# A change to a kernel

A Trainium2 kernel in raw Bass. Each change is traced through the code before it is run; then its result is given, and at the end why.

## The inputs

From the reference program:

~~~python
kernel_name = 'mk_seq_preln_d1_jaxref_r8_a8cc95'
~~~

The reference program's inputs, by name, type and shape:

~~~text
L0_attn_x: float32 [1, 2048, 256]
L0_attn_w_qkv: float32 [384, 256]
L0_attn_w_proj: float32 [256, 256]
L0_attn_q_gain: float32 [16]
L0_ffn_w_router: float32 [256, 8]
L0_ffn_w1: float32 [8, 256, 176]
L0_ffn_w2: float32 [8, 176, 256]
L0_ffn_w3: float32 [8, 256, 176]
L0_ffn_ws1: float32 [256, 352]
L0_ffn_ws2: float32 [352, 256]
L0_ffn_ws3: float32 [256, 352]
~~~

## The kernel

This version passes the check below. Parts that the changes do not touch are left out, as marked.

~~~python
from contextlib import ExitStack
import numpy as np
import concourse.bass as bass
from concourse import mybir
ALU = mybir.AluOpType
ACT = mybir.ActivationFunctionType
AX = mybir.AxisListType.X
F32 = mybir.dt.float32
F32R = mybir.dt.float32r
BF16 = mybir.dt.bfloat16
I32 = mybir.dt.int32
P = 128
T = 2048
D = 256
KD = D // P
NT = T // P
CH = 512
TPC = CH // P
NC = T // CH
NH, NKV, HD = 16, 4, 16
HPG = NH // NKV
QKV = (NH + 2 * NKV) * HD
HS = HPG + 1
SLOT = 64
PAIRS = HPG // 2
VW = 32
GROUP = 128
E, F, FS = 8, 176, 352
FH = F // 2
UP = 2 * F
SH = -(-FS // P)
FLAT = NC * SH
# ... lines 33 to 40 stand in the diff
LN_EPS = 1e-05
SCALE = HD ** -0.5
SMALL_STEPS = 11
EXP_LOW, EXP_HIGH = -80.0, 70.0
NPB = 4
NSB = 3
LAG = 2
UNITS = [(j, kt) for j in range(NC) for kt in range(TPC * (j + 1))]
NU = len(UNITS)
LAST_OF = [max(u for u, (c, _) in enumerate(UNITS) if c == j) for j in range(NC)]
ROUNDS = NC
QKD = (HS + 1) * HD
HI, LO = 0, 1
Q_PARTS, K_PARTS = (HI, LO, HI), (HI, HI, LO)
MOVES = 2 * len(Q_PARTS) + len(K_PARTS)
K_BY_ACT = 2
# ... lines 57 to 66 left out
FIRST_GROUP = {
    7: [("round", 0, 2)], 8: [("out", 0, 0)], 12: [("out", 0, 1)], 14: [("round", 0, 3)],
    24: [("out", 0, 2)], **{30 + 2 * r: [("round", 1, r)] for r in range(ROUNDS)}, NU - 1: [("weights",)],
}
MID_GROUP = {1: [("out", 1, 3)], 4: [("out", 0, 0)], 12: [("out", 0, 1)], 24: [("out", 0, 2)], **NEXT_ROUNDS}
LAST_GROUP = {
    1: [("out", 1, 3)], 4: [("out", 0, 0)], 5: [("step", 0, 0)], 6: [("step", 1, 0)], 8: [("step", 2, 0)],
    9: [("step", 3, 0)], 12: [("out", 0, 1)], 14: [("step", 4, 0)], 15: [("step", 5, 0)], 16: [("step", 0, 1)],
    17: [("step", 1, 1)], 18: [("step", 6, 0)], 19: [("step", 2, 1)], 20: [("step", 3, 1)], 22: [("step", 7, 0)],
    24: [("out", 0, 2)], 26: [("step", 4, 1)], 27: [("step", 5, 1)], 28: [("step", 0, 2)], 29: [("step", 1, 2)],
    30: [("step", 6, 1)], 31: [("step", 2, 2)], 32: [("step", 3, 2)], 34: [("step", 7, 1)], 37: [("step", 4, 2)],
}
STEPS = 8
AFTER = {
    (0, 0): [("out", 0, 3), ("step", 5, 2)], (1, 0): [("step", 6, 2), ("step", 0, 3), ("step", 1, 3)],
    (2, 0): [("step", 2, 3)], (2, 1): [("step", 3, 3)], (3, 0): [("step", 7, 2)],
    (5, 0): [("step", 4, 3), ("step", 5, 3)], (6, 0): [("step", 6, 3)], (7, 1): [("step", 7, 3)],
# ... lines 84 to 86 left out
X_FIRST = 2
X_MID = X_FIRST + uses(FIRST_GROUP)
X_LAST = X_MID + (NKV - 2) * uses(MID_GROUP)
def round_use(g, c):
    if g == 0 and c < X_FIRST:
        return c + 1
    schedule, base = (FIRST_GROUP, X_FIRST) if g < 2 else (MID_GROUP, X_MID + (g - 2) * uses(MID_GROUP))
    before = [v for u in sorted(schedule) for v in schedule[u]]
    return base + before.index(("round", min(g, 1), c)) + 1
# ... lines 96 to 110 left out
def build(nc, x, w_qkv, w_proj, q_gain, w_router, w1, w2, w3, ws1, ws2, ws3, rope_cos, rope_sin, out):
    x_t = x.rearrange("a (t p) d -> (a p) t d", p=P)
    out_t = out.rearrange("a (t p) d -> (a p) t d", p=P)
    with ExitStack() as ctx:
        def sb(name, shape, dt, where=ctx):
            return where.enter_context(nc.sbuf_tensor(name, shape, dt))
        def sem(name):
            return ctx.enter_context(nc.semaphore(name))
# ... lines 119 to 122 left out
        before_b = sb("before_b", [P, P], BF16)
        ones_b = sb("ones_b", [P, P], BF16)
        levels = sb("levels", [P, NT], F32)
        numbers = sb("numbers", [P, TILES], F32)
        bases = sb("bases", [P, E], F32)
        wpT = sb("wpT", [P, KD, D], F32R)
        wr_f = sb("wr_f", [P, KD, E], F32)
        wr = sb("wr", [P, KD, 2, E], F32R)
        stats = sb("stats", [P, NT, 6], F32)
        y_scale = sb("y_scale", [P, NT], F32)
        sc = sb("sc", [P, 4, TPC, E], F32)
        sel_b = sb("sel_b", [P, TPC + 1, E], BF16)
        choice = sb("choice", [P, 2, TPC, E], F32)
        picked = sb("picked", [P, 2, TPC, E], F32)
        cw = sb("cw", [P, 3, TPC], F32)
# ... lines 138 to 143 stand in the diff
        tile_r = sb("tile_r", [P, TILES], I32)
        mv = sb("mv", [P, NT, 2], F32)
        sm = sb("sm", [P, 5, NT * HS], F32)
        x_aff = sb("x_aff", [P, 2, NT], F32)
        y_sb = sb("y_sb", [P, NT, D], F32)
        v_sb = sb("v_sb", [P, NT, VW], F32)
        o_sb = sb("o_sb", [P, CH], F32)
        rec = sb("rec", [P, TPC, HPG], F32)
        attn = ExitStack()
        prob = sb("prob", [P, NPB, HPG, CH], F32, attn)
        qk = sb("qk", [P, 2, PAIRS + 1, T], F32R, attn)
        attn.close()
        w2_parts = sb("w2_parts", [P, 2, E, 2, D], F32R)
        sil = sb("sil", [P, 2, CH], F32)
        hid = sb("hid", [P, 2, CH], F32)
        hid_hi = sb("hid_hi", [P, 2, CH], F32R)
        hid_lo = sb("hid_lo", [P, 2, CH], F32R)
        tail = ExitStack()
        xs_3 = sb("xs_3", [P, 2, TPC, ROW], F32, tail)
# ... lines 163 to 168 left out
        sb("hold_xs_3", [P, 2 * TPC * ROW - 8 * P * KD], F32, last)
# ... lines 170 to 172 left out
        xs_0 = sb("xs_0", [P, 2, TPC, ROW], F32, last)
        cmp_ = sb("cmp_", [P, 2, TPC, E, E], F32, last)
        xs_1 = sb("xs_1", [P, 2, TPC, ROW], F32, last)
        last.close()
        moe = ExitStack()
        xg = sb("xg", [P, NXG, ROW], F32, moe)
# ... lines 179 to 184 left out
        sb("hold_parity", [P, (PAIRS + 1) * T], F32)
        prep = ExitStack()
        qkv = sb("qkv", [P, NT, QKV], F32, prep)
        over = ExitStack()
        x_sb = sb("x_sb", [P, NT, D], F32, over)
        over.close()
        qT = sb("qT", [P, 2, T], F32R, prep)
        wk_a = sb("wk_a", [P, NT, HS, HD], F32, prep)
        wk_b = sb("wk_b", [P, NT, HS + 1, HD], F32, prep)
        wk_c = sb("wk_c", [P, NT, HS, HD], F32, prep)
        part1 = sb("part1", [P, QKV * D // P], BF16, prep)
        part2 = sb("part2", [P, QKV * D // P + QKV * D // P // GROUP], BF16, prep)
        xT_hi = sb("xT_hi", [P, 2, KD, CH], F32R, prep)
        xT_lo = sb("xT_lo", [P, 2, KD, CH], F32R, prep)
        tern = sb("tern", [P, 2, 3, D], BF16, prep)
        wload = sb("wload", [P, 2, 3, D], F32, prep)
        wb_proj = sb("wb_proj", [P, 2 * D], BF16, prep)
        cos_sb = sb("cos_sb", [P, NT, HD], F32, prep)
        sin_sb = sb("sin_sb", [P, NT, HD], F32, prep)
        gain = sb("gain", [P, NH], F32, prep)
        shift = sb("shift", [P, NH], F32, prep)
        small_w = sb("small_w", [P, 3, NH], F32, prep)
        shift_rows = sb("shift_rows", [P, NH, HD], F32, prep)
# ... lines 208 to 214 stand in the diff
        over_x2.close()
        x2T = sb("x2T", [P, NC, 2, KD, CH], F32R)
        w13_hi = sb("w13_hi", [P, KD, E, UP], F32R)
        w13_lo = sb("w13_lo", [P, KD, E, UP], F32R)
        ws_hi = sb("ws_hi", [P, KD, 2, FS], F32R)
        ws_lo = sb("ws_lo", [P, KD, 2, FS], F32R)
        ws2_hi = sb("ws2_hi", [P, SH, D], F32R)
        ws2_lo = sb("ws2_lo", [P, SH, D], F32R)
        stage = sb("stage", [P, NST, PIECE_COLS], F32)
        x2T_hi, x2T_lo = ([x2T[:, NC - 1 - j, h] for j in range(NC)] for h in range(2))
        ps = ctx.enter_context(nc.psum_tensor("ps", [P, 8, CH], F32))
        O_BANK, X_BANK = 6, 7
        xb = ps[:, X_BANK, :].bitcast(BF16)
        ld_w = [sem("ld_w_qkv"), sem("ld_w_proj")]
        ld_x = [sem(f"ld_x{c}") for c in range(NC)]
# ... lines 230 to 233 left out
        consts = sem("consts")
# ... lines 235 to 256 left out
        ld_first_k = [sem(f"ld_first_k{c}") for c in range(K_BY_ACT)]
        x_full = sem("x_full")
        x_free = sem("x_free")
        v_ready = sem("v_ready")
        s_ready = sem("s_ready")
        exp_done = sem("exp_done")
        mask_done = sem("mask_done")
        pv_done = sem("pv_done")
        o_copied = sem("o_copied")
        piece_hi = sem("piece_hi")
        piece_done = sem("piece_done")
        yT_hi_ready = sem("yT_hi_ready")
        x2_ready = sem("x2_ready")
        x2T_hi_ready = sem("x2T_hi_ready")
        logit_ready = sem("logit_ready")
        score_ready = sem("score_ready")
        sel_ready = sem("sel_ready")
        slots_ready = sem("slots_ready")
        ids_ready = sem("ids_ready")
        zeroed = sem("zeroed")
        copied_pool = sem("copied_pool")
        copied_act = sem("copied_act")
        padded = sem("padded")
        sent = [sem(f"sent{j}") for j in range(NC)]
        h1_ready = sem("h1_ready")
        h3_ready = sem("h3_ready")
        sil_ready = sem("sil_ready")
        hid_ready = sem("hid_ready")
        hid_hi_ready = sem("hid_hi_ready")
# ... lines 286 to 291 stand in the diff
        xt_psum = sem("xt_psum")
        xt_hi_ready = sem("xt_hi_ready")
        xt_lo_ready = sem("xt_lo_ready")
        up_psum = sem("up_psum")
        sil2_ready = sem("sil2_ready")
        hid2_ready = sem("hid2_ready")
        ht_psum = sem("ht_psum")
        ht_hi_ready = sem("ht_hi_ready")
        ht_lo_ready = sem("ht_lo_ready")
        y_psum = sem("y_psum")
        yl_ready = sem("yl_ready")
        yo_ready = sem("yo_ready")
        landed = [sem(f"landed{i}") for i in range(NYO)]
# ... lines 305 to 311 stand in the diff
            for n, part in enumerate(Q_PARTS):
                if part == want:
                    queue.dma_start(qk_f[n:P:4, (g + 1) % 2, hf, cs],
                                    qT_f[2 * HD * hf:2 * HD * (hf + 1), part, cs]).then_inc(done, 16)
        def move_k(queue, g, c, want, done):
            cs = slice(c * CH, (c + 1) * CH)
            for n, part in enumerate(K_PARTS):
                if part == want:
                    queue.dma_start(qk_f[n:P:4, (g + 1) % 2, PAIRS, cs], qT_f[HPG * HD:QKD, part, cs]).then_inc(done, 16)
        def step_use(n, j):
            return X_LAST + ORDER.index(("step", n, j)) + 1
        def bank_of(use):
            after_attention = use - X_LAST - len(ORDER) + uses(AFTER)
            return O_BANK if after_attention > 1 and after_attention % 2 == 0 else X_BANK
        def line(ap):
            return ap.rearrange("p t h d -> p (t h d)")
# ... lines 328 to 332 left out
        def piece_parts(n):
            buf = stage[:, n % NST, :]
            kind, *at = PIECES[n]
            if kind == "shared":
                k, = at
                return [(buf[:, 0:2 * FS].rearrange("p (w f) -> p w f", w=2), ws_hi[:, k], ws_lo[:, k])]
            if kind == "shared down":
# ... lines 340 to 342 left out
            if kind == "up":
# ... lines 344 to 355 left out
        def _(sp):
            sp.dma_start(x_sb[:, 0:TPC, :], x_t[:, 0:TPC, :]).then_inc(ld_x[0], 16)
            sp.dma_start(wload[:, 0, :, :], w_qkv.rearrange("(r p) d -> p r d", p=P)).then_inc(ld_w[0], 16)
            for c in range(1, NC):
                sp.dma_start(x_sb[:, TPC * c:TPC * (c + 1), :], x_t[:, TPC * c:TPC * (c + 1), :]).then_inc(ld_x[c], 16)
            sp.dma_start(gain[:], q_gain.partition_broadcast(P)).then_inc(ld_small, 16)
            sp.dma_start(wr_f[:], w_router.rearrange("(k p) e -> p k e", p=P)).then_inc(ld_small, 16)
            sp.dma_start(cos_sb[:], rope_cos.rearrange("(t p) d -> p t d", p=P)).then_inc(ld_small, 16)
            sp.dma_start(sin_sb[:], rope_sin.rearrange("(t p) d -> p t d", p=P)).then_inc(ld_small, 16)
            sp.dma_start(wload[:, 1, 0:2, :], w_proj.rearrange("(r p) d -> p r d", p=P)).then_inc(ld_w[1], 16)
            def move_shifts(g):
                for hf in range(2):
                    half, row = divmod((2 * g + hf) * 2 * HD, P)
                    sp.dma_start(qk_f[3:P:4, (g + 1) % 2, hf, :].rearrange("p (a c) -> p a c", c=P),
                                 shT_f[row:row + 2 * HD, half, :].unsqueeze(1).broadcast_to([2 * HD, T // P, P])
                                 ).then_inc(ld_qk[0], 16)
            def move(g, c):
                if g == 0 and c == 0:
                    move_shifts(g)
                for want, ready, at in ((HI, hi_taken, NC * g + c + 1), (LO, x_free, round_use(g, c))):
                    sp.wait_ge(ready, at)
                    for hf in range(2):
                        move_q(sp, g, c, hf, want, ld_qk[c])
                    if g > 0 or c >= K_BY_ACT:
# ... lines 380 to 407 stand in the diff
            sp.dma_start(res[:], x_t[:, 0:TPC, :]).then_inc(ld_res, 16)
            sp.wait_ge(x_free, X_LAST)
            for c in range(NC):
                sp.wait_ge(ld_qk[c], moved(NKV - 1, c))
            for n, (kind, *at) in enumerate(PIECES):
                if n >= NST:
                    sp.wait_ge(piece_done, n - NST + 1)
                buf, done = stage[:, n % NST, :], ld_stage[n % NST]
                if kind == "shared":
                    k, = at
                    for w, src in enumerate((ws1, ws3)):
                        sp.dma_start(buf[:, w * FS:(w + 1) * FS], src[k * P:(k + 1) * P, :]).then_inc(done, 16)
                elif kind == "shared down":
                    for m in range(SH):
                        r = shared_rows(m)
                        sp.dma_start(buf[0:r, m * D:(m + 1) * D], ws2[m * P:m * P + r, :]).then_inc(done, 16)
                elif kind == "up":
                    w, k, half = at
                    sp.dma_start(buf[:, 0:E // 2 * F].rearrange("p (e f) -> p e f", f=F),
                                 (w1, w3)[w][half * E // 2:(half + 1) * E // 2, k * P:(k + 1) * P, :].rearrange(
                                     "e d f -> d e f")).then_inc(done, 16)
                else:
                    h, pair = at
                    sp.dma_start(buf[0:FH, 0:2 * D].rearrange("p (e d) -> p e d", d=D),
                                 w2[2 * pair:2 * pair + 2, h * FH:(h + 1) * FH, :].rearrange("e f d -> f e d")
                                 ).then_inc(done, 16)
                if n in RES_AFTER:
# ... lines 435 to 441 stand in the diff
                row = nc.sync.value_load(tile_r[0:1, i:i + 1], min_val=0, max_val=ROWS - P)
                if i >= NXG:
                    last_use = i - NXG
                    sp.wait_ge(landed[last_use % NYO], 16 * (last_use // NYO + 1))
                sp.dma_start(xg[:, i % NXG, :], rows_d[bass.ds(row, P), :]).then_inc(ld_xg[i % NXG], 16)
            for b in range(NYO):
                sp.wait_ge(landed[b], 16 * len(range(b, TILES, NYO)))
            for c in range(NC):
                for w in range(2):
                    sp.dma_start(yfin[:, c, w], pair_d[w * T + c * CH:w * T + (c + 1) * CH, :].rearrange(
                        "(t p) d -> p t d", p=P)).then_inc(ld_fin[c], 16)
            for c in range(NC):
                sp.wait_ge(fin_ready, c + 1)
                sp.dma_start(out_t[:, c * TPC:(c + 1) * TPC, :], y_sb[:, c * TPC:(c + 1) * TPC, :]).then_inc(st_out, 16)
            sp.wait_ge(st_out, 16 * NC)
        @block.gpsimd
        def _(pool):
            nc.gpsimd.memset(ident[:], 0.0).then_inc(consts, 1)
            nc.gpsimd.memset(ident_b[:], 0.0).then_inc(consts, 1)
            for t in (below, upto, before_b, ones_b):
                nc.gpsimd.memset(t[:], 1.0).then_inc(consts, 1)
            for t in (v_sb, sel_b, pads, shift_rows):
                nc.gpsimd.memset(t[:], 0.0).then_inc(consts, 1)
            pool.wait_ge(consts, 10)
            nc.gpsimd.memset(v_sb[:, :, HD:HD + 1], 1.0).then_inc(consts, 1)
            for t in (ident, ident_b):
                nc.gpsimd.affine_select(out=t[:], in_=t[:], compare_op=ALU.not_equal, fill=1.0, base=0,
                                        pattern=[[-1, P]], channel_multiplier=1).then_inc(consts, 1)
            for t, keep in ((below, ALU.is_gt), (upto, ALU.is_ge)):
                nc.gpsimd.affine_select(out=t[:], in_=t[:], compare_op=keep, fill=0.0, base=0,
                                        pattern=[[1, E], [-1, E]], channel_multiplier=0).then_inc(consts, 1)
# ... lines 473 to 480 stand in the diff
                pool.wait_ge(consts, numbered + 3)
                numbered += 2
            assert numbered == CONSTS - 2
            nc.gpsimd.tensor_copy(reach[:], bases[:]).then_inc(consts, 1)
            pool.wait_ge(ld_small, 64)
            steps = {"n": 0}
            def small(ins):
                steps["n"] += 1
                ins.then_inc(small_done, 1)
                pool.wait_ge(small_done, steps["n"])
            G = nc.gpsimd
            bound, minus, over = small_w[:, 0, :], small_w[:, 1, :], small_w[:, 2, :]
            small(G.tensor_scalar(bound, gain[:], float(HD), 0.0, ALU.mult, ALU.max))
            small(G.tensor_scalar(minus, gain[:], -float(HD), 0.0, ALU.mult, ALU.max))
            small(G.tensor_tensor(bound, bound, minus, ALU.add))
            small(G.tensor_scalar(over, bound, -2.0, (EXP_HIGH - EXP_LOW) / SCALE, ALU.mult, ALU.add))
            small(G.tensor_scalar(over, over, 0.0, -1.0, ALU.max, ALU.mult))
            small(G.tensor_scalar(over, over, EXP_HIGH / SCALE, 0.0, ALU.add, ALU.max))
# ... lines 499 to 507 left out
            for c in range(1, NC):
                for t in range(TPC * c, TPC * (c + 1)):
                    ins = nc.gpsimd.tensor_scalar(x_sb[:, t, :], x_sb[:, t, :], x_aff[:, 0, t:t + 1],
                                                  x_aff[:, 1, t:t + 1], ALU.mult, ALU.add)
                ins.then_inc(xn_ready, 1)
            def mask(g, u):
                pool.wait_ge(exp_done, NSB + 2 * NU * g + 2 * (u + 1))
# ... lines 515 to 517 left out
                nc.gpsimd.affine_select(out=t, in_=t, compare_op=ALU.is_ge, fill=0.0, base=0,
                                        pattern=[[0, HPG], [1, P]], channel_multiplier=-1).then_inc(mask_done, 1)
            def low_piece(n):
                pool.wait_ge(piece_hi, n + 1)
                for src, hi, lo in piece_parts(n):
                    ins = nc.gpsimd.tensor_tensor(lo, src, hi.bitcast(F32), ALU.subtract)
                ins.then_inc(piece_done, 1)
            with pool.Fori(0, NKV - 1) as g:
                for u in range(NU):
                    if on_diagonal(u):
                        mask(g, u)
            def number_rows(j):
                if j == 2:
                    pool.wait_ge(sent[0], 16 * 2 * TPC)
                if j == 0:
                    pool.wait_ge(x_full, step_use(0, 0))
                nc.gpsimd.iota(xs_of[j][:, :, :, ID].bitcast(I32), pattern=[[T, 2], [P, TPC]], base=j * CH,
                               channel_multiplier=1).then_inc(ids_ready, 1)
            def second_copy(j):
                pool.wait_ge(x2_ready, j + 1)
# ... lines 538 to 544 stand in the diff
                    else:
                        pool.wait_ge(copied_act, j - 1)
                    pool.wait_ge(slots_ready, j + 1)
                for t in range(2 * part, 2 * part + 2):
                    for w in range(2):
                        nc.gpsimd.indirect_dma_start(
                            out=rows_d, out_offset=bass.IndirectOffsetOnAxis(ap=slots[:, j % 2, w, t:t + 1], axis=0),
                            in_=xs_of[j][:, w, t, :], in_offset=None).then_inc(sent[j], 16)
            for u in range(NU):
                if on_diagonal(u):
                    mask(NKV - 1, u)
                for n in LOW_PIECES.get(u, ()):
                    if n == 5:
                        send_rows(0, 0)
                        send_rows(0, 1)
                        second_copy(1)
# ... lines 561 to 602 left out
            for i in range(TILES):
                pool.wait_ge(yo_ready, i + 1)
                nc.gpsimd.indirect_dma_start(
                    out=pair_d, out_offset=bass.IndirectOffsetOnAxis(ap=xg[:, i % NXG, ID:ID + 1].bitcast(I32), axis=0),
                    in_=yo[:, i % NYO, :], in_offset=None).then_inc(landed[i % NYO], 16)
        @block.scalar
        def _(act):
# ... lines 610 to 649 left out
            def exps(g, u):
                c0 = first_col(u)
                for hf in range(2):
                    n = 2 * u + hf
                    act.wait_ge(s_ready, 2 * NU * g + n + 1)
                    if hf == 0:
                        act.wait_ge(pv_done, NU * g + u + 1)
# ... lines 657 to 674 left out
            def steps(events):
                for kind, *args in events:
                    if kind == "step" and args[0] in (0, 1, 4, 5):
                        high_part(*args)
            for u in range(NU):
# ... lines 680 to 682 left out
            with act.Fori(1, NKV - 1) as g:
                for u in range(NU):
                    exps(g, u)
            for u in range(NU):
# ... lines 687 to 701 left out
            act.wait_ge(pv_done, NPB + NU * NKV)
# ... lines 703 to 739 left out
            for i in range(TILES + 2):
                if i < TILES:
                    tile_silu(i)
                if 1 <= i <= TILES:
                    tile_hidden_high(i - 1)
                if i + 2 < TILES:
# ... lines 746 to 749 left out
        def _(dve):
            chain = {"n": 0, "base": 0}
            def link(ins):
                chain["n"] += 1
                ins.then_inc(vseq, 1)
                dve.wait_ge(vseq, chain["base"] + chain["n"])
            def looped(turn, per_turn):
                chain["before"] = chain["base"] + chain["n"]
                chain["base"], chain["n"] = chain["before"] + turn * per_turn, 0
            def loop_ends(turns, per_turn):
                assert chain["n"] == per_turn, (chain["n"], per_turn)
                chain["base"], chain["n"] = chain["before"] + turns * per_turn, 0
            V = nc.vector
            def rsqrt(n, src, mult, eps):
                a, i, y, t = (sm[:, q, 0:n] for q in (0, 1, 3, 2))
                link(V.tensor_scalar(a, src, mult, eps, ALU.mult, ALU.add))
                link(V.tensor_single_scalar(i.bitcast(I32), a.bitcast(I32), 1, ALU.logical_shift_right))
                link(V.tensor_scalar(y.bitcast(I32), i.bitcast(I32), -1.0, float(0x5f3759df), ALU.mult, ALU.add))
                for _ in range(3):
                    link(V.tensor_tensor(t, y, y, ALU.mult))
                    link(V.scalar_tensor_tensor(t, t, -0.5, a, ALU.mult, ALU.mult))
                    link(V.scalar_tensor_tensor(y, t, 1.5, y, ALU.add, ALU.mult))
# ... lines 772 to 776 left out
            def group_scales(n, rows):
# ... lines 778 to 782 left out
                link(V.tensor_reduce(total, mag.rearrange("p (g c) -> p g c", g=gr), AX, ALU.add))
                link(V.tensor_single_scalar(scale_b, total, 1.0 / GROUP, ALU.mult))
                link(V.tensor_single_scalar(scale_b, scale_b, FLOOR, ALU.max))
                V.tensor_copy(scale_f, scale_b)
                link(V.tensor_single_scalar(low, scale_b, 257.0 / 512.0, ALU.mult))
            def ternary(n, rows):
# ... lines 789 to 794 left out
                for g in range(gr):
                    c = slice(g * GROUP, (g + 1) * GROUP)
                    ins = V.scalar_tensor_tensor(val[:, c], mag[:, c], low[:, g:g + 1], sign[:, c], ALU.is_gt, ALU.mult)
                link(ins)
                for g in range(gr):
                    c = slice(g * GROUP, (g + 1) * GROUP)
                    ins = V.scalar_tensor_tensor(diff[:, c], val[:, c], scale_f[:, g:g + 1], wb[:, c], ALU.mult,
                                                 ALU.subtract)
                link(ins)
                V.tensor_tensor(wt, wb, diff, ALU.add).then_inc(tern_ready, 1)
# ... lines 805 to 810 left out
            def affine_x(c0, c1):
# ... lines 812 to 817 left out
                ins = V.scalar_tensor_tensor(x_aff[:, 1, t0:t1], mv[:, t0:t1, 0], -1.0, rs, ALU.mult, ALU.mult)
# ... lines 819 to 833 left out
            def columns_qk(g, t0, t1):
                q = qkv[:, t0:t1, bass.ds(g * HPG * HD, HPG * HD)].rearrange("p t (h d) -> p t h d", d=HD)
                return q, qkv[:, t0:t1, bass.ds(g * HD + NH * HD, HD)]
            def squares_qk(g, t0, t1):
# ... lines 838 to 840 left out
                V.tensor_tensor(a[:, :, 0:HPG, :], q, q, ALU.mult)
                link(V.tensor_tensor(a[:, :, HPG, :], k, k, ALU.mult))
                link(V.tensor_reduce(sm[:, 4, 0:nt * HS], a.rearrange("p t h d -> p (t h) d"), AX, ALU.add))
            def scale_qk(g, t0, t1):
# ... lines 845 to 848 left out
                gq = gain[:, bass.ds(g * HPG, HPG)].unsqueeze(1).broadcast_to([P, nt, HPG])
                link(V.tensor_tensor(rs[:, :, 0:HPG], rs[:, :, 0:HPG], gq, ALU.mult))
                V.tensor_tensor(b[:, :, 0:HPG, :], q, rs[:, :, 0:HPG].unsqueeze(3).broadcast_to([P, nt, HPG, HD]),
                                ALU.mult)
                link(V.tensor_tensor(b[:, :, HPG, :], k, rs[:, :, HPG:HS].broadcast_to([P, nt, HD]), ALU.mult))
# ... lines 854 to 856 left out
            def rotate(t0, t1):
# ... lines 858 to 860 left out
                cos = cos_sb[:, t0:t1].unsqueeze(2).broadcast_to([P, nt, HS, HD])
                V.tensor_tensor(a, b[:, :, 0:HS], cos, ALU.mult)
                for to, frm in ((0, half), (half, 0)):
                    sin = sin_sb[:, t0:t1, to:to + half].unsqueeze(2).broadcast_to([P, nt, HS, half])
                    ins = V.tensor_tensor(c[:, :, :, to:to + half], b[:, :, 0:HS, frm:frm + half], sin, ALU.mult)
                link(ins)
                V.tensor_tensor(flat(b[:, :, 0:HPG]), flat(a[:, :, 0:HPG]), flat(c[:, :, 0:HPG]), ALU.add)
                twice = lambda ap: ap[:, :, HPG, :].unsqueeze(2).broadcast_to([P, nt, 2, HD])
                link(V.tensor_tensor(b[:, :, HPG:, :], twice(a), twice(c), ALU.add))
                dve.sem_inc(rot_ready, 1)
            xuse = {"base": 0, "n": 0}
            def next_use():
                xuse["n"] += 1
                dve.wait_ge(x_full, xuse["base"] + xuse["n"])
# ... lines 875 to 884 left out
            def values(g):
                dve.wait_ge(pv_done, NPB + NU * g)
                V.tensor_copy(v_sb[:, :, 0:HD], qkv[:, :, bass.ds(g * HD + (NH + NKV) * HD, HD)]
                              ).then_inc(v_ready, 1)
            def copy_output(g, j):
                dve.wait_ge(pv_done, NPB + NU * g + LAST_OF[j] + 1)
                V.tensor_copy(o_sb[:], ps[:, O_BANK, :]).then_inc(o_copied, 1)
            def take_output(g, j):
# ... lines 893 to 895 left out
                for t in range(TPC):
                    ins = V.tensor_tensor(
                        y_sb[:, TPC * j + t, bass.ds(g * HPG * HD, HPG * HD)].rearrange("p (h d) -> p h d", d=HD),
                        o[:, t, :, 0:HD], rec[:, t, :].unsqueeze(2).broadcast_to([P, HPG, HD]), ALU.mult)
# ... lines 900 to 903 left out
            dve.wait_ge(consts, CONSTS)
# ... lines 905 to 919 left out
            dve.wait_ge(qkv_ready, NT)
            values(0)
            take_round(0, 1)
            squares_qk(0, 2 * TPC, NT)
            copy_output(0, 0)
            scale_qk(0, 2 * TPC, NT)
# ... lines 926 to 928 left out
            rotate(3 * TPC, NT)
            output(0, 1)
            take_round(0, 3)
            norm_qk(1, 0, NT)
            output(0, NC - 2)
            rotate(0, NT)
# ... lines 935 to 944 left out
            with dve.Fori(1, NKV - 1) as g:
                looped(g - 1, PER_GROUP)
                xuse["base"], xuse["n"] = X_MID + (g - 1) * uses(MID_GROUP), 0
                take_output(g - 1, NC - 1)
                output(g, 0)
                norm_qk(g + 1, 0, NT)
                output(g, 1)
                rotate(0, NT)
# ... lines 953 to 959 left out
            xuse["base"], xuse["n"] = X_LAST, 0
# ... lines 961 to 977 left out
            def rms_scale(j):
                ms = sm[:, 4, 0:TPC]
                link(V.tensor_tensor(ms, mv[:, RMS, 0], mv[:, RMS, 0], ALU.mult))
                link(V.tensor_tensor(ms, ms, mv[:, RMS, 1], ALU.add))
                link(V.tensor_copy(y_scale[:, TPC * j:TPC * (j + 1)], rsqrt(TPC, ms, 1.0, RMS_EPS)))
            def next_bank():
                next_use()
                return bank_of(xuse["base"] + xuse["n"])
# ... lines 986 to 994 left out
            def add_residual(n, j):
# ... lines 996 to 999 left out
                for t in range(t0, t0 + 2):
                    ins = V.scalar_tensor_tensor(rows_of(j)[:, t, :], ps[:, bank, (t - t0) * D:(t - t0 + 1) * D],
                                                 y_scale[:, TPC * j + t:TPC * j + t + 1], res[:, t, :], ALU.mult, ALU.add)
# ... lines 1003 to 1007 left out
            def scale_x2(j):
# ... lines 1009 to 1011 left out
                for t in range(TPC):
                    ins = V.tensor_scalar(xs_of[j][:, 0, t, 0:D], rows_of(j)[:, t, :], mv[:, t, 0:1], sm[:, 3, t:t + 1],
                                          ALU.subtract, ALU.mult)
                ins.then_inc(x2_ready, 1)
            def logits(j):
                bank = next_bank()
                lg = ps[:, bank, 0:TPC * 2 * E].rearrange("p (t c e) -> p t e c", t=TPC, c=2)
                link(V.tensor_reduce(sc[:, 0], lg, AX, ALU.add))
                dve.sem_inc(x_free, 1)
                dve.sem_inc(logit_ready, 1)
            def choose(j):
                dve.wait_ge(score_ready, j + 1)
                s, rank = sc[:, 2], sc[:, 3]
                link(V.tensor_single_scalar(s, sc[:, 1], 1.0, ALU.add))
                link(V.reciprocal(s, s))
                mine = s.unsqueeze(3).broadcast_to([P, TPC, E, E])
                other = s.unsqueeze(2).broadcast_to([P, TPC, E, E])
                V.tensor_tensor(cmp_[:, 0], other, mine, ALU.is_gt)
                link(V.tensor_tensor(cmp_[:, 1], other, mine, ALU.is_equal))
                link(V.tensor_tensor(cmp_[:, 1], cmp_[:, 1], below[:].unsqueeze(1).broadcast_to([P, TPC, E, E]),
                                     ALU.mult))
                link(V.tensor_tensor(cmp_[:, 0], cmp_[:, 0], cmp_[:, 1], ALU.add))
                link(V.tensor_reduce(rank, cmp_[:, 0], AX, ALU.add))
# ... lines 1035 to 1037 left out
                link(V.tensor_tensor(picked[:], choice[:], s.unsqueeze(1).broadcast_to([P, 2, TPC, E]), ALU.mult))
                link(V.tensor_reduce(cw[:, 0:2], picked[:], AX, ALU.add))
                link(V.tensor_tensor(cw[:, 2], cw[:, 0], cw[:, 1], ALU.add))
                link(V.reciprocal(cw[:, 2], cw[:, 2]))
                link(V.tensor_tensor(xs_of[j][:, :, :, WEIGHT], cw[:, 0:2], cw[:, 2].unsqueeze(1).broadcast_to([P, 2, TPC]),
                                     ALU.mult))
            def place(j):
                bank = next_bank()
                got = ps[:, bank, 0:(TPC + 1) * E].rearrange("p (t e) -> p t e", e=E)
                at = sc[:, 3]
                link(V.tensor_tensor(at, got[:, 0:TPC], reach[:].unsqueeze(1).broadcast_to([P, TPC, E]), ALU.add))
                link(V.tensor_tensor(picked[:], choice[:], at.unsqueeze(1).broadcast_to([P, 2, TPC, E]), ALU.mult))
                if j >= 2:
                    dve.wait_ge(sent[j - 2], 16 * 2 * TPC)
                link(V.tensor_reduce(cw[:, 0:2], picked[:], AX, ALU.add))
                V.tensor_copy(slots[:, j % 2], cw[:, 0:2]).then_inc(slots_ready, 1)
                link(V.tensor_tensor(reach[:], reach[:], got[:, TPC], ALU.add))
                dve.sem_inc(x_free, 1)
            def list_tiles():
# ... lines 1057 to 1068 stand in the diff
                link(V.tensor_tensor(past, numbers[:].unsqueeze(2).broadcast_to([P, TILES, E]),
                                     count.unsqueeze(1).broadcast_to([P, TILES, E]), ALU.is_ge))
                link(V.tensor_reduce(te[:, 0], past, AX, ALU.add))
                V.tensor_single_scalar(tile_e[:], te[:, 0], float(E - 1), ALU.min).then_inc(experts_ready, 1)
                link(V.tensor_tensor(past, past, back.unsqueeze(1).broadcast_to([P, TILES, E]), ALU.mult))
                link(V.tensor_reduce(te[:, 1], past, AX, ALU.add))
                link(V.scalar_tensor_tensor(te[:, 1], numbers[:], float(P), te[:, 1], ALU.mult, ALU.add))
                V.tensor_copy(tile_r[:], te[:, 1]).then_inc(rows_ready, 1)
            def hidden(n):
                r = shared_rows(n % SH)
                dve.wait_ge(sil_ready, n + 1)
                dve.wait_ge(h3_ready, n + 1)
                if n >= 2:
                    dve.wait_ge(hid_hi_ready, n - 1)
                    dve.wait_ge(hid_lo_ready, n - 1)
                V.tensor_tensor(hid[0:r, n % 2, :], sil[0:r, n % 2, :], ps[0:r, 2 + n % 2, :], ALU.mult
                                ).then_inc(hid_ready, 1)
            def take_shared(j):
                dve.wait_ge(down_done, SH * (j + 1))
                V.tensor_tensor(rows_of(j).rearrange("p t d -> p (t d)"), ps[:, 4:6, :].rearrange("p b c -> p (b c)"),
                                rows_of(j).rearrange("p t d -> p (t d)"), ALU.add).then_inc(evicted, 1)
# ... lines 1090 to 1184 left out
            assert X_LAST + len(ORDER) == xuse["base"] + xuse["n"]
# ... lines 1186 to 1190 left out
            def tile_hidden(i):
                dve.wait_ge(sil2_ready, i + 1)
                V.scalar_tensor_tensor(hid2[:, i % 2, :], sil2[:, i % 2, :], xg[:, i % NXG, WEIGHT:WEIGHT + 1],
                                       ps[:, i % 2, F:UP], ALU.mult, ALU.mult).then_inc(hid2_ready, 1)
# ... lines 1195 to 1199 left out
            def tile_out(i):
# ... lines 1201 to 1203 left out
                V.tensor_tensor(yo[:, i % NYO, :], ps[:, 4 + i % 2, 0:D], yl[:, i % 2, :], ALU.add).then_inc(yo_ready, 1)
            tile_low(0)
            tile_low(1)
            for i in range(TILES + 2):
                if i < TILES:
# ... lines 1209 to 1211 left out
                if 1 <= i <= TILES:
                    tile_hidden_low(i - 1)
                if i + 2 < TILES:
# ... lines 1215 to 1217 left out
            for c in range(NC):
                dve.wait_ge(ld_fin[c], 32)
                for w in range(2):
                    ins = V.tensor_tensor(rows_of(c), rows_of(c), yfin[:, c, w], ALU.add)
# ... lines 1222 to 1225 left out
        def _(pe):
# ... lines 1227 to 1230 left out
            pe.wait_ge(consts, CONSTS)
# ... lines 1232 to 1263 left out
            xuse = {"base": 0, "n": 0}
            def next_use():
                pe.wait_ge(x_free, xuse["base"] + xuse["n"])
                xuse["n"] += 1
            def turn_round(c, parts):
                pe.wait_ge(rot_ready, parts)
                if isinstance(xuse["base"], int) and xuse["base"] + xuse["n"] == 0:
# ... lines 1271 to 1294 left out
            pe.wait_ge(qkv_ready, NT)
            def scores(g, u, par):
                j, kt = UNITS[u]
                c0 = first_col(u)
                for hf in range(2):
                    n = 2 * u + hf
                    prev = n - NSB if n >= NSB else [q - 2 * NU for q in range(2 * NU) if q % NSB == n][-1]
                    pe.wait_ge(exp_done, NSB + 2 * NU * g + prev + 1)
# ... lines 1303 to 1311 left out
                    ins.then_inc(s_ready, 1)
            diagonal = [u for u in range(NU) if on_diagonal(u)]
            def times_values(g, u):
# ... lines 1315 to 1322 left out
                else:
                    pe.wait_ge(exp_done, NSB + 2 * NU * g + 2 * (u + 1))
# ... lines 1325 to 1339 left out
            def step(n, j):
# ... lines 1341 to 1343 left out
                assert use == xuse["base"] + xuse["n"]
# ... lines 1345 to 1375 left out
                else:
# ... lines 1377 to 1379 left out
                    for t in range(TPC):
                        n_after = TPC - t
                        ins = M(ps[:, bank, (t + 1) * E:(TPC + 1) * E].rearrange("p (t e) -> p t e", e=E), ones_b[:],
                                sel_b[:, t, :].unsqueeze(1).broadcast_to([P, n_after, E]), start=False,
                                stop=(t == TPC - 1), skip_group_check=True)
                    ins.then_inc(x_full, 1)
            def exchange(g, schedule, q, parts_next):
                for kind, *args in schedule.get(q, ()):
                    if kind == "out":
                        turn_output(g - args[0], args[1])
                    elif kind == "round" and args[0] == 1:
                        turn_round(args[1], parts_next)
                    elif kind == "round":
                        turn_round(args[1], 1 + args[1])
                    elif kind == "weights":
# ... lines 1395 to 1397 left out
                    else:
                        step(*args)
            def attend(g, schedule, following, parts_next=None):
                for q in range(NU):
# ... lines 1402 to 1404 left out
                    elif u < NU:
                        scores(g, u, (g + 1) % 2)
                    elif following:
                        scores(g + 1, u - NU, g % 2)
# ... lines 1409 to 1418 left out
            for g in range(1, NKV - 1):
                xuse["base"], xuse["n"] = X_MID + (g - 1) * uses(MID_GROUP), 0
                attend(g, MID_GROUP, True, NC + 1 + g)
                assert xuse["n"] == uses(MID_GROUP)
            xuse["base"], xuse["n"] = X_LAST, 0
# ... lines 1424 to 1458 left out
            def after(key):
                for kind, *args in AFTER.get(key, ()):
                    if kind == "out":
                        turn_output(NKV - 1, args[1])
                    else:
                        step(*args)
            pe.wait_ge(exp_done, NSB + 2 * NU * NKV)
# ... lines 1466 to 1480 left out
            def tile_up(i, e):
                pe.wait_ge(xt_lo_ready, i + 1)
                n = 0
                for a, w in ((xt_hi, w13_hi), (xt_hi, w13_lo), (xt_lo, w13_hi)):
                    for k in range(KD):
                        ins = M(ps[:, i % 2, 0:UP], a[:, i % 2, k, :],
                                w[:, k, bass.ds(e, 1), :].rearrange("p e f -> p (e f)"), start=(n == 0),
# ... lines 1488 to 1496 left out
            def tile_down(i, e):
# ... lines 1498 to 1500 left out
                for h in range(2):
                    M(ps[:, 4 + i % 2, :], ht_hi[0:FH, i % 2, h, :],
                      w2_parts[0:FH, h, bass.ds(e, 1), :, :].rearrange("p e c d -> p (e c d)"), start=(h == 0),
                      stop=False, skip_group_check=True)
                for h in range(2):
                    ins = M(ps[:, 4 + i % 2, 0:D], ht_lo[0:FH, i % 2, h, :],
                            w2_parts[0:FH, h, bass.ds(e, 1), 0, :].rearrange("p e d -> p (e d)"), start=False,
                            stop=(h == 1), skip_group_check=True)
                ins.then_inc(y_psum, 1)
            def expert_of(i):
                return nc.tensor.value_load(tile_e[0:1, i:i + 1], min_val=0, max_val=E - 1)
# ... lines 1512 to 1517 left out
            for i in range(TILES + 2):
                if i < TILES:
                    tile_up(i, expert[i])
                if 1 <= i <= TILES:
                    tile_turn_hidden(i - 1)
                if i + 2 < TILES:
# ... lines 1524 to 1533 left out
def rope_tables():
    inv = (np.float32(1.0) / np.float32(10000.0) ** (np.arange(0, HD, 2, dtype=np.float32) / np.float32(HD)))
    angle = np.outer(np.arange(T, dtype=np.float32), inv.astype(np.float32)).astype(np.float32)
    c, s = np.cos(angle).astype(np.float32), np.sin(angle).astype(np.float32)
    return np.concatenate([c, c], 1), np.concatenate([s, -s], 1)
def kernel(**inputs):
# ... lines 1540 to 1543 left out
    def give(name, a):
        a = np.ascontiguousarray(a)
        arrays[f"in_{name}"] = a
        args[name] = nc.dram_tensor(f"in_{name}", a.shape, mybir.dt.from_np(a.dtype), kind="ExternalInput").ap()
# ... lines 1548 to 1552 left out
    args["out"] = nc.dram_tensor("out", (1, T, D), F32, kind="ExternalOutput").ap()
# ... lines 1554 to 1556 left out
~~~

## The check

Each version is built for the chip and then run in the instruction-level simulator with its race detector on. The run must end, and the outputs must be finite and agree with the reference within bounds. A version can fail by a data race, a semaphore race, a deadlock, NaN or inf, wrong values, a read of memory that it has not written, or a refusal by the build. The simulator fills memory that was never written with NaN and refuses most reads of bytes that still belong to an earlier tile. The race detector takes semaphore waits and drains, with what follows from them, as order. Queue order serves between TensorE's matmuls and transposes, except in the row-tile case below; on another engine it does not order a compute instruction's write after an earlier compute instruction's read, whatever the distance. It also counts as data races, when nothing orders them, two engines on one PSUM bank and 32-partition quadrant, reads included; two matmuls from different row tiles of one tiling mode into one bank and quadrant; and two Pool instructions in which different Q7 cores both read or both write the same 16 partitions, the cores being counted from each operand's start partition. A wait on an engine's compute instruction covers its earlier compute instructions. Most reads of SBUF or PSUM bytes last written under another tensor's name are refused, padding included.

## Change 1, to the kernel above

~~~diff
--- before.py
+++ after.py
@@ -33,8 +33,9 @@
 TILES = (2 * T - E) // P + E
 NYO = 4
 SPARE = TILES - 2 * T // P
-ROWS = E * T + SPARE * P
-PADS = 15
+SEG = T + P
+ROWS = E * SEG + SPARE * P
+PADS = E + SPARE
 ID, WEIGHT = D, D + 1
 ROW = D + 2
 RMS_EPS = 1.1920929e-07
@@ -138,6 +139,7 @@
         ints = sb("ints", [P, TILES], I32)
         slots = sb("slots", [P, 2, 2, TPC], I32)
         reach = sb("reach", [P, E], F32)
+        ends = sb("ends", [P, E], I32)
         tl = sb("tl", [P, 3, E], F32)
         te = sb("te", [P, 2, TILES], F32)
         tile_e = sb("tile_e", [P, TILES], I32)
@@ -208,7 +210,7 @@
         shT = sb("shT", [P, 2, P], F32R, prep)
         wqT = sb("wqT", [P, KD, QKV], F32R, prep)
         pads = sb("pads", [P, 1, ROW], F32, prep)
-        pad_ids = sb("pad_ids", [P, ROWS // P, 1], I32, prep)
+        pad_ids = sb("pad_ids", [P, PADS, 1], I32, prep)
         prep.close()
         over_x2 = ExitStack()
         yfin = sb("yfin", [P, NC, 2, TPC, D], F32, over_x2)
@@ -286,6 +288,7 @@
         hid_lo_ready = sem("hid_lo_ready")
         down_done = sem("down_done")
         evicted = sem("evicted")
+        ends_ready = sem("ends_ready")
         rows_ready = sem("rows_ready")
         experts_ready = sem("experts_ready")
         ld_xg = [sem(f"ld_xg{i}") for i in range(NXG)]
@@ -305,7 +308,8 @@
         ld_fin = [sem(f"ld_fin{c}") for c in range(NC)]
         fin_ready = sem("fin_ready")
         rows_d = nc.dram_tensor("rows_by_expert", (ROWS, ROW), F32, kind="Internal").ap()
-        pair_d = nc.dram_tensor("pair_out", (2 * T + ROWS, D), F32, kind="Internal").ap()
+        pads_d = nc.dram_tensor("pad_rows", (PADS * P, ROW), F32, kind="Internal").ap()
+        pair_d = nc.dram_tensor("pair_out", (2 * T + PADS * P, D), F32, kind="Internal").ap()
         qk_f, qT_f, shT_f = (t[:].bitcast(F32) for t in (qk, qT, shT))
         def move_q(queue, g, c, hf, want, done):
             cs = slice(c * CH, (c + 1) * CH)
@@ -380,28 +384,21 @@
                         move_k(sp, g, c, want, ld_qk[c])
                 if g > 0 and c == 0:
                     move_shifts(g)
-            def clear_rows(b0, b1):
-                for b in range(b0, b1):
-                    sp.dma_start(rows_d[b * PADS * P:(b + 1) * PADS * P, :].rearrange("(k p) c -> p k c", p=P),
-                                 pads[:].broadcast_to([P, PADS, ROW])).then_inc(zeroed, 16)
-            blocks = ROWS // (PADS * P)
             sp.wait_ge(ones_ready, 2)
             sp.wait_ge(shift_ready, 1)
             for c in range(NC):
                 move(0, c)
             sp.wait_ge(consts, CONSTS)
-            clear_rows(0, 3)
+            sp.dma_start(pads_d.rearrange("(k p) c -> p k c", p=P), pads[:].broadcast_to([P, PADS, ROW])).then_inc(zeroed, 16)
             for c in range(NC):
                 move(1, c)
-            sp.wait_ge(s_ready, 2 * NU)
-            clear_rows(3, blocks)
+            sp.wait_ge(zeroed, 16)
+            sp.dma_start(pads_d[:, ID:ID + 1].rearrange("(k p) c -> p k c", p=P), pad_ids[:].bitcast(F32),
+                         allow_slow_non_contiguous=True).then_inc(padded, 16)
             for c in range(NC):
                 move(2, c)
-            sp.wait_ge(zeroed, 16 * blocks)
-            for b in range(blocks):
-                sp.dma_start(rows_d[b * PADS * P:(b + 1) * PADS * P, ID:ID + 1].rearrange("(k p) c -> p k c", p=P),
-                             pad_ids[:, b * PADS:(b + 1) * PADS, :].bitcast(F32),
-                             allow_slow_non_contiguous=True).then_inc(padded, 16)
+            sp.wait_ge(padded, 16)
+            sp.dma_start(rows_d[E * SEG:ROWS, :], pads_d[E * P:PADS * P, :]).then_inc(padded, 16)
             for c in range(NC):
                 move(3, c)
             sp.wait_ge(s_ready, 2 * NU * (NKV - 1))
@@ -435,7 +432,12 @@
                     j = RES_AFTER[n]
                     sp.wait_ge(x_free, step_use(3, j - 1))
                     sp.dma_start(res[:], x_t[:, j * TPC:(j + 1) * TPC, :]).then_inc(ld_res, 16)
+            sp.wait_ge(ends_ready, 1)
+            for e in range(E):
+                end = nc.sync.value_load(ends[0:1, e:e + 1], min_val=e * SEG, max_val=e * SEG + T)
+                sp.dma_start(rows_d[bass.ds(end, P), :], pads_d[e * P:(e + 1) * P, :]).then_inc(padded, 16)
             sp.wait_ge(rows_ready, 1)
+            sp.wait_ge(padded, 16 * (2 + E))
             for j in range(NC):
                 sp.wait_ge(sent[j], 16 * 2 * TPC)
             for i in range(TILES):
@@ -473,8 +475,8 @@
             nc.gpsimd.affine_select(out=before_b[:], in_=before_b[:], compare_op=ALU.is_gt, fill=0.0, base=0,
                                     pattern=[[1, P]], channel_multiplier=-1).then_inc(consts, 1)
             numbered = 16
-            nc.gpsimd.iota(pad_ids[:, :, 0], pattern=[[P, ROWS // P]], base=2 * T, channel_multiplier=1).then_inc(consts, 1)
-            for to, n, step in ((levels[:], NT, P), (numbers[:], TILES, 1), (bases[:], E, T)):
+            nc.gpsimd.iota(pad_ids[:, :, 0], pattern=[[P, PADS]], base=2 * T, channel_multiplier=1).then_inc(consts, 1)
+            for to, n, step in ((levels[:], NT, P), (numbers[:], TILES, 1), (bases[:], E, SEG)):
                 nc.gpsimd.iota(ints[:, 0:n], pattern=[[step, n]], base=0, channel_multiplier=0).then_inc(consts, 1)
                 pool.wait_ge(consts, numbered + 2)
                 nc.gpsimd.tensor_copy(to, ints[:, 0:n]).then_inc(consts, 1)
@@ -538,7 +540,6 @@
                 nc.gpsimd.tensor_copy(xs_of[j][:, 1, :, 0:D], xs_of[j][:, 0, :, 0:D]).then_inc(copied_pool, 1)
             def send_rows(j, part):
                 if part == 0:
-                    pool.wait_ge(padded, 16 * (ROWS // (PADS * P)))
                     pool.wait_ge(ids_ready, j + 1)
                     if j < 2:
                         pool.wait_ge(copied_pool, j + 1)
@@ -1057,12 +1058,13 @@
                 count, tiles, back = tl[:, 0], tl[:, 1], tl[:, 2]
                 wide = cmp_[:].rearrange("p a t e f -> p (a t e f)")
                 over = wide[:, 0:E * NT].rearrange("p (e k) -> p e k", k=NT)
+                V.tensor_copy(ends[:], reach[:]).then_inc(ends_ready, 1)
                 link(V.tensor_tensor(count, reach[:], bases[:], ALU.subtract))
                 link(V.tensor_tensor(over, count.unsqueeze(2).broadcast_to([P, E, NT]),
                                      levels[:].unsqueeze(1).broadcast_to([P, E, NT]), ALU.is_gt))
                 link(V.tensor_reduce(tiles, over, AX, ALU.add))
                 prefix = wide[:, 0:E * E].rearrange("p (e f) -> p e f", f=E)
-                V.tensor_scalar(back, tiles, -float(P), float(T), ALU.mult, ALU.add)
+                V.tensor_scalar(back, tiles, -float(P), float(SEG), ALU.mult, ALU.add)
                 link(V.tensor_tensor(prefix, upto[:], tiles.unsqueeze(1).broadcast_to([P, E, E]), ALU.mult))
                 link(V.tensor_reduce(count, prefix, AX, ALU.add))
                 past = wide[:, 0:TILES * E].rearrange("p (i e) -> p i e", e=E)
~~~

### Trace

1. The hunks, in order.
 - Constants: `SEG = T + P` = 2176, `ROWS = E * SEG + SPARE * P`, `PADS = E + SPARE`.
 - New SBUF tensor `ends` [P, 8] I32. `pad_ids` shrinks from ROWS // P columns to PADS. New semaphore `ends_ready`.
 - New DRAM tensor `pads_d`; `pair_d` shrinks to 2T + PADS*P rows.
 - SP: `clear_rows` and its loops go, with the `s_ready` 2*NU wait. One zero DMA, one id DMA and one spare DMA take their place. Eight register-addressed pad DMAs come after the pieces, with a wait on `padded`.
 - Pool: iotas for `pad_ids` and `bases` change; the `padded` wait in `send_rows` goes.
 - DVE: `ends` is copied from `reach`; `back` uses SEG.

2. Numbers. TILES = 4088 // 128 + 8 = 39 and SPARE = 39 - 32 = 7. ROWS was 17280 and is now 17408 + 896 = 18304. PADS = 15, as before. `pads_d` has 1920 rows and `pair_d` 4096 + 1920 = 6016.

3. Shapes of the new DMAs. `pads_d` rearranged is [128, 15, 258], and `pads[:].broadcast_to([P, PADS, ROW])` has that shape. The id column is [128, 15, 1] against `pad_ids` [128, 15, 1]. The spare copy is rows 17408 to 18304 (896) from rows 1024 to 1920 (896). Each end copy is 128 rows to 128 rows. The partition stays in dim 0 on the SBUF side, and nothing casts, so the SP queue may carry all of them.

4. Are the tile rows still right? `bases` is e*2176. `back` = 2176 - 128*tiles. For tile i of expert e, the sum over past experts gives 128*i + e*2176 - 128*(tiles before e), which is e*2176 + 128*(i - prefix). First tile: row 0 if expert 0 has rows. A tile past all eight experts gets 17408 + 128*(i - total). The total is at least 32, so the last offset is at most 17408 + 768 = 18176 = ROWS - P. The load's bound holds.

5. Does any tile read a row nobody wrote? Each expert's rows are e*SEG to `reach[e]`, since `slots` come from `reach` plus the exclusive rank. tiles = ceil(count/128), so the last tile runs at most 127 rows past the end. The pad DMA writes end to end + 127. With count 0 no tile exists; with count 128 the tile stops exactly at the end. With count 2048, end + P = (e+1)*SEG, so the neighbour's segment is untouched. Spare tiles read the spare block, fully written. Rows between end + 128 and the next segment stay unwritten but no tile names them. The coverage is complete.

6. Are pad ids legal and unique for the final scatter? Ids are 4096 + 128k + p for k < 15, at most 6015, inside `pair_d`. Expert e uses block k = e and only in its last tile; spare tiles use k = 8 to 14, one block each. So no id repeats within a DMA or between tiles. `yfin` reads only rows below 4096.

7. Order inside the pad chain. The zero DMA increments `zeroed`; `sp.wait_ge(zeroed, 16)` precedes the id DMA into the same bytes. `sp.wait_ge(padded, 16)` precedes the spare DMA, which reads `pads_d`, and so also every end DMA. When the wait for 16 runs, only the id DMA has been issued on `padded`, so no later increment can help it. Then come 16 for spare and 8*16 for ends: 160 = 16*(2+E), the full sum. `wait_ge(padded, 16 * (2 + E))` and the `sent[j]` waits stand before the first `xg` load. The Trainium skill's DMA page says only the full completion count means landed; both waits are full counts.

8. Removed `padded` wait on Pool: can a scatter now meet a pad write? Scatter rows lie in e*SEG to end - 1. The spare write lies at 17408 and above. The end writes begin at `reach[e]` after the last `place`, hence above every slot. They may be in flight together, but their bytes are disjoint. Would a detector that takes a scatter as touching all of `rows_d` object? The scatters of one `send_rows` stand back to back with no wait between them, and would conflict with each other under such a view. The concrete addresses separate this pair as well.

9. The removed `sp.wait_ge(s_ready, 2 * NU)` stood before `move(2, c)`, which writes `qk` parity (2+1)%2 = 1, the parity that group 0's scores read. Is this write now unguarded? Inside `move`, SP waits `hi_taken` for 8 + c + 1 before the first `move_q`. The round for group 2 is turned by PE in `attend` of g = 1 through MID_GROUP, after group 0's scores have been issued. TensorE matmuls complete in order, and the copy counted by `hi_taken` needs the round's `x_full`. So group 0's reads precede. `move_shifts(2)` runs after these waits, as `g > 0 and c == 0` follows them.

10. Could `ld_qk[c]` now receive group 2's increments while PE waits for group 1's? The position of NEXT_ROUNDS is left out. The same MID_GROUP governs both g = 1 and g = 2, and `move(3, c)` had no `s_ready` wait for group 1's scores ahead of it: its guard is `hi_taken` and `x_free` only. `move(2, c)` now rests on the identical relation one group earlier, so the removed wait paced the bulk clears.

11. Lifetimes of `pads` and `pad_ids`, in `prep`, reused by `x2T`, weights and `stage`. SP waits `zeroed` 16 and `padded` 16 before `move(2..3)`, `res` and all stage loads. Writers of those later tensors follow from that group's data or `ld_stage`. The spare and end DMAs read DRAM only. Shrinking `pad_ids`, the last tensor of `prep`, moves nothing.

12. `ends`: who writes it? `V.tensor_copy(ends[:], reach[:])` after `place(3)`, whose reach update is a `link`, waited for. The increment rides on the copy and SP waits `ends_ready` 1 before `value_load`. The next DVE instruction only reads `reach`. Values are integers below 2^24, so the conversion is exact; e*SEG <= end <= e*SEG + T matches the bounds. Allocation grows 32 B ahead of all overlays, so they shift together; the total cannot be formed from printed lines.

13. Does SP hang at `ends_ready`? It stands where `rows_ready` already stood, and that increment comes later in the same `list_tiles`. Nothing between needs SP. `consts`: one iota, three pairs, as before, so `CONSTS - 2` holds. Iota step 2176 is small.

14. Weighing. No certain fault appears. The riskiest new access is the register-addressed write `rows_d[bass.ds(end, P), :]` beside scatters in flight, closed by `ends` being the final `reach`, above every slot, and by the two waits before `xg`. Second is the dropped `s_ready` wait, closed by `hi_taken`. The residue of doubt is the hidden schedule and the SBUF and semaphore totals. The version is expected to pass.

Verdict before the run: it passes the check (chance of passing: 80 in 100).

### Result

The version passed the check. It also gave the right result on a Trainium2 chip.

## Why change 1 passed

A near version produced NaN or inf:

~~~text
NonfiniteError: rows_by_expert has 29440 nan elements, 89.14728682170544%
~~~

From that version to this one (the hunks that bear on the fault; 6 others are left out):

~~~diff
--- before.py
+++ after.py
@@ -34,6 +34,7 @@
 NYO = 4
 SPARE = TILES - 2 * T // P
-ROWS = E * T + SPARE * P
-PADS = 15
+SEG = T + P
+ROWS = E * SEG + SPARE * P
+PADS = E + SPARE
 ID, WEIGHT = D, D + 1
 ROW = D + 2
@@ -208,5 +210,6 @@
         shT = sb("shT", [P, 2, P], F32R, prep)
         wqT = sb("wqT", [P, KD, QKV], F32R, prep)
-        pads = sb("pads", [P, ROWS // P, 2], F32, prep)
+        pads = sb("pads", [P, 1, ROW], F32, prep)
+        pad_ids = sb("pad_ids", [P, PADS, 1], I32, prep)
         prep.close()
         over_x2 = ExitStack()
@@ -304,5 +309,6 @@
         fin_ready = sem("fin_ready")
         rows_d = nc.dram_tensor("rows_by_expert", (ROWS, ROW), F32, kind="Internal").ap()
-        pair_d = nc.dram_tensor("pair_out", (2 * T + ROWS, D), F32, kind="Internal").ap()
+        pads_d = nc.dram_tensor("pad_rows", (PADS * P, ROW), F32, kind="Internal").ap()
+        pair_d = nc.dram_tensor("pair_out", (2 * T + PADS * P, D), F32, kind="Internal").ap()
         qk_f, qT_f, shT_f = (t[:].bitcast(F32) for t in (qk, qT, shT))
         def move_q(queue, g, c, hf, want, done):
@@ -379,9 +385,4 @@
                 if g > 0 and c == 0:
                     move_shifts(g)
-            def mark_pads(b0, b1):
-                for b in range(b0, b1):
-                    sp.dma_start(rows_d[b * PADS * P:(b + 1) * PADS * P, ID:ROW].rearrange("(k p) c -> p k c", p=P),
-                                 pads[:, b * PADS:(b + 1) * PADS, :], allow_slow_non_contiguous=True).then_inc(padded, 16)
-            blocks = ROWS // (PADS * P)
             sp.wait_ge(ones_ready, 2)
             sp.wait_ge(shift_ready, 1)
@@ -389,11 +390,14 @@
                 move(0, c)
             sp.wait_ge(consts, CONSTS)
-            mark_pads(0, 3)
+            sp.dma_start(pads_d.rearrange("(k p) c -> p k c", p=P), pads[:].broadcast_to([P, PADS, ROW])).then_inc(zeroed, 16)
             for c in range(NC):
                 move(1, c)
-            sp.wait_ge(s_ready, 2 * NU)
-            mark_pads(3, blocks)
+            sp.wait_ge(zeroed, 16)
+            sp.dma_start(pads_d[:, ID:ID + 1].rearrange("(k p) c -> p k c", p=P), pad_ids[:].bitcast(F32),
+                         allow_slow_non_contiguous=True).then_inc(padded, 16)
             for c in range(NC):
                 move(2, c)
+            sp.wait_ge(padded, 16)
+            sp.dma_start(rows_d[E * SEG:ROWS, :], pads_d[E * P:PADS * P, :]).then_inc(padded, 16)
             for c in range(NC):
                 move(3, c)
@@ -429,5 +433,10 @@
                     sp.wait_ge(x_free, step_use(3, j - 1))
                     sp.dma_start(res[:], x_t[:, j * TPC:(j + 1) * TPC, :]).then_inc(ld_res, 16)
+            sp.wait_ge(ends_ready, 1)
+            for e in range(E):
+                end = nc.sync.value_load(ends[0:1, e:e + 1], min_val=e * SEG, max_val=e * SEG + T)
+                sp.dma_start(rows_d[bass.ds(end, P), :], pads_d[e * P:(e + 1) * P, :]).then_inc(padded, 16)
             sp.wait_ge(rows_ready, 1)
+            sp.wait_ge(padded, 16 * (2 + E))
             for j in range(NC):
                 sp.wait_ge(sent[j], 16 * 2 * TPC)
@@ -1051,4 +1059,5 @@
                 wide = cmp_[:].rearrange("p a t e f -> p (a t e f)")
                 over = wide[:, 0:E * NT].rearrange("p (e k) -> p e k", k=NT)
+                V.tensor_copy(ends[:], reach[:]).then_inc(ends_ready, 1)
                 link(V.tensor_tensor(count, reach[:], bases[:], ALU.subtract))
                 link(V.tensor_tensor(over, count.unsqueeze(2).broadcast_to([P, E, NT]),
~~~

The easiest place to break is the zero fill of pad rows. An expert's last tile is loaded whole by `rows_d[bass.ds(row, P), :]`, including rows that no token's scatter wrote.

The near version's `mark_pads` wrote only `ID:ROW` of `rows_d`, two of 258 columns, so columns 0 to 255 of a pad row were never written. Its message fits exactly: 29440 / 0.8914728682 = 33024 = 128 x 258, one tile load, and 29440 = 115 x 256. That is a tile with 115 pad rows and 13 token rows, whose data columns are NaN. The message does not name the instruction; the `xg` load is the likely one.

The passing version fills whole `pads_d` rows from `pads[:].broadcast_to([P, PADS, ROW])` and waits `zeroed` 16. It then writes the ids and waits `padded` 16. `rows_d[bass.ds(end, P), :]` receives full 258-column rows from each expert's `end`, and the spare block is copied likewise. A last tile overruns its end by at most 127 rows, so 128 suffice. `SEG = T + P` keeps that write in its segment even at count 2048, and `sp.wait_ge(padded, 16 * (2 + E))` holds the loads for all ten DMAs on `padded`: the id write, the spare copy and the eight end copies.

That unwritten memory reads as NaN comes from the check's rules.

The trace in hindsight. The forecast was right. Step 5 decided it, with step 7 for order: every row that a tile names is written in full before the first `xg` load. It did not stress that all 258 columns matter, which the near run shows.

Step 11 is false in "SP waits `zeroed` 16 and `padded` 16 before `move(2..3)`": the `padded` wait stands after `move(2, c)` and before `move(3, c)`.

Step 10 asks about `ld_qk[c]` but closes on likeness to `move(3, c)`. Steps 9 and 10 rest on the left-out NEXT_ROUNDS and `hi_taken` increments, and step 12 on the left-out calls of `place`. Step 8 guesses how the detector treats scatters.

The pass settles those doubts for the checker, and that SBUF and semaphores fit. The chip result was also right.

To carry over. When a whole-buffer clear is replaced by clears at data-dependent ends, check that they cover every row and every column that the later tile loads read, and that a full-count wait on them stands before the first load.
